# A change to a kernel

A Trainium2 kernel in raw Bass. Each change is traced through the code before it is run; then its result is given, and at the end why.

## The inputs

The reference program's inputs, by name, type and shape:

~~~text
x: float32 [4, 512, 512]
ctx_2048: float32 [4, 1601, 512]
L0_attn_Wi: float32 [512, 512]
L0_attn_Wf: float32 [512, 512]
L0_attn_Wg: float32 [512, 512]
L0_attn_Wo: float32 [512, 512]
L0_attn_gnorm_w: float32 [512]
L0_xattn_Wq: float32 [512, 512]
L0_xattn_Wk: float32 [512, 512]
L0_xattn_Wv: float32 [512, 512]
L0_ffn_w_ln1: float32 [512]
L0_ffn_wq: float32 [512, 512]
L0_ffn_bq: float32 [512]
L0_ffn_wk: float32 [512, 512]
L0_ffn_bk: float32 [512]
L0_ffn_wv: float32 [512, 512]
L0_ffn_bv: float32 [512]
L0_ffn_wo: float32 [512, 512]
L0_ffn_w_ln2: float32 [512]
L0_ffn_w_router: float32 [512, 8]
L0_ffn_w_gate_e: float32 [8, 512, 352]
L0_ffn_w_up_e: float32 [8, 512, 352]
L0_ffn_w_down_e: float32 [8, 352, 512]
L0_ffn_w_sh_gate: float32 [512, 1408]
L0_ffn_w_sh_up: float32 [512, 1408]
L0_ffn_w_sh_down: float32 [1408, 512]
L0_ffn_w_sh_eg: float32 [512, 1]
~~~

## The kernel

This version passes the check below. Parts that the changes do not touch are left out, as marked.

~~~python
import math
from contextlib import ExitStack
import numpy as np
import concourse.bass as bass
from concourse import mybir
F32 = mybir.dt.float32
F32R = mybir.dt.float32r
BF16 = mybir.dt.bfloat16
ALU = mybir.AluOpType
ACT = mybir.ActivationFunctionType
AX_X = mybir.AxisListType.X
P = 128
B, T, H = 4, 512, 512
KC = H // P
TT = T // P
N = 512
XH, XD = 32, 16
CTX = 1601
CT = -(-CTX // P)
# ... lines 20 to 25 left out
NEXP, MI, SI = 8, 352, 1408
IT = [(0, 128), (128, 128), (256, 96)]
# ... lines 28 to 30 left out
UNIT_BUFS = 4
# ... lines 32 to 34 left out
    def done(self, ins):
        ins.then_inc(self.sem, 1)
        self.n += 1
    def wait(self):
        self.eng.wait_ge(self.sem, self.base + self.n)
def apart(eng, sem, value, s_apart):
    eng.wait_ge(sem, value)
# ... lines 42 to 57 stand in the diff
        return got if len(got) > 1 else got[0]
    def clear(self):
        PASSED.extend(self.sems)
    def clear_passed(self):
        if PASSED:
            self.nc.clear_and_free_semaphores(list(PASSED))
            PASSED.clear()
# ... lines 65 to 69 left out
    def tile(self, name, at, *shape, dt=F32):
        assert at % 8 == 0 and at + math.prod(shape) <= self.columns
        return self.nc.alloc_sbuf_tensor_at(f"{self.name}_{name}", [P, *shape], dt, offset=self.offset + 4 * at)[:]
def identities(nc, ident, ident16):
    with ExitStack() as stack:
        s_id = Memory(nc, stack).sem("identity")
        block = stack.enter_context(nc.Block())
# ... lines 77 to 83 left out
def product3(pe, out, lhs_hi, lhs_lo, rhs_hi, rhs_lo, chunks, first=True, last=True):
    terms = [(a, b) for c in range(chunks) for a, b in ((lhs_hi, rhs_hi), (lhs_hi, rhs_lo), (lhs_lo, rhs_hi))]
    for i, (a, b) in enumerate(terms):
        c = i // 3
        mm = pe.matmul(out, a(c), b(c), start=first and i == 0, stop=last and i == len(terms) - 1)
    return mm
# ... lines 90 to 96 left out
class CrossStart:
    LOADED, SPLIT, MEANS, ROOTS = 4, 2, 3, 2
    def __init__(self, E):
        U = KC * H
# ... lines 101 to 107 left out
class LayerNorm:
    STEPS = 3 * TT
    def __init__(self, dve, X, row, tiles, own, s_ve, s_rstd, s_apart, b):
        self.dve, self.X, self.row, self.own, self.b = dve, X, row, own, b
        self.stats, self.mv, self.ve, self.rstd = tiles
        self.s_ve, self.s_rstd, self.s_apart = s_ve, s_rstd, s_apart
    def tile(self, t):
        return one(self.X[:, bass.ds(self.row(t), 1), :])
# ... lines 116 to 139 left out
def hgrn(nc, X, ident, d):
    with ExitStack() as stack:
        m = Memory(nc, stack, "r_")
        U = KC * H
# ... lines 144 to 169 left out
        _, bank = m.banks()
        gate_bank = lambda n, g: bank[(3 * n + g) % 5]
        y_bank, ss_bank = bank[5:7], bank[7]
# ... lines 173 to 178 left out
        s_whi, s_wlo, s_x, s_xhi, s_xlo = m.sem("whi", "wlo", "x", "xhi", "xlo")
# ... lines 180 to 193 left out
        place = lambda n, g: 2 * g + n if n < 2 else 3 * n + g
# ... lines 195 to 197 left out
        def _(sp):
# ... lines 199 to 201 left out
            for i, t in PIECES[2:]:
# ... lines 203 to 206 left out
                if (i, t) == (2, 3):
                    sp.wait_ge(s_xlo0, KC)
                    sp.dma_start(x_raw[:], d["xT"][:, T:2 * T].rearrange("(k p) n -> p k n", p=P)).then_inc(s_x, 16)
# ... lines 210 to 214 left out
            for b in range(1, B):
                if b > 1:
                    sp.wait_ge(s_xlo, b - 1)
                    sp.dma_start(x_raw[:], d["xT"][:, b * T:(b + 1) * T].rearrange("(k p) n -> p k n", p=P)).then_inc(s_x, 16)
# ... lines 219 to 266 left out
        def _(act):
# ... lines 268 to 283 left out
            def split_x(b):
                act.wait_ge(s_x, b * 16)
# ... lines 286 to 288 left out
            def sigmoids(n, js):
                for j in js:
                    g, s = ((0, 1.0), (1, 1.0), (1, -1.0), (2, 1.0))[j]
                    act.wait_ge(s_gate, place(n, g) + 1)
# ... lines 293 to 341 left out
        def _(dve):
# ... lines 343 to 364 left out
            def gated(n):
                q, t = n % 2, n % KC
                dve.wait_ge(s_sig, n * 4 + 1)
                dve.tensor_tensor(v[:], gate_bank(n, 0), sig[:, q, 0, :], ALU.mult).then_inc(s_v, 1)
                dve.wait_ge(s_v, n + 1)
                dve.wait_ge(s_sig, n * 4 + 3)
                own.done(dve.tensor_tensor(v[:], v[:], sig[:, q, 2, :], ALU.mult))
                own.wait()
                if n == B * KC - 1:
                    low_queries(1)
                if n >= 2:
                    dve.wait_ge(s_acc, n - 1)
                dve.tensor_tensor_scan(o[:, q, :], sig[:, q, 1, :], v[:], 0.0, ALU.mult, ALU.add).then_inc(s_o, 1)
                dve.wait_ge(s_sig, n * 4 + 4)
                dve.tensor_tensor(sg[:], gate_bank(n, 2), sig[:, q, 3, :], ALU.mult).then_inc(s_free, 1)
                dve.wait_ge(s_o, n + 1)
                dve.wait_ge(s_free, n + 1)
                if n == 0:
                    dve.wait_ge(s_gw, 16)
                if n >= 2:
                    dve.wait_ge(s_ohi, n - 1)
                dve.scalar_tensor_tensor(og[:, q, :], o[:, q, :], gw[:, t:t + 1], sg[:], ALU.mult, ALU.mult).then_inc(s_og, 1)
# ... lines 387 to 457 left out
        def _(pe):
# ... lines 459 to 482 left out
            def project(b):
# ... lines 484 to 488 left out
                for t in range(TT):
                    last = pe.matmul(ss_bank[:, t:t + 1], sumsq[:, 1, t * P:(t + 1) * P], ones[:], start=t == 0, stop=True, skip_group_check=True)
# ... lines 491 to 541 left out
class Timeline:
# ... lines 543 to 602 left out
    def softmax(self):
# ... lines 604 to 621 left out
        done, line_up = 0, self.QT + self.KU
# ... lines 623 to 677 left out
        for h in range(1, 2 * B):
            last = put_at["T", self.unit_of("KV", h * CT + CT - 1)]
# ... lines 680 to 683 left out
def cross_attention(nc, X, regions, first, begun, ident, d):
# ... lines 685 to 698 left out
    with ExitStack() as stack:
        m = Memory(nc, stack, "c_")
        R, S, A, Q = regions
        sw_hi, sw_lo, h_hi, h_lo, qk_hi, qk_lo = first
        N = Region(nc, m, "N", 2 * UNIT_BUFS * XH)
# ... lines 704 to 741 left out
        psum, bank = m.banks()
# ... lines 743 to 748 left out
        s_put, s_x, s_t, s_q, s_k, s_v = m.sem("put", "x", "t", "q", "k", "v")
# ... lines 750 to 768 left out
        def _(sp):
            def store_keys(piece):
                _, h, first, tiles = line.parts(piece.i)
# ... lines 772 to 830 left out
                    if (piece.kind, piece.i) == ("T", line.unit_of("KV", tile)):
# ... lines 832 to 950 left out
        def _(dve):
# ... lines 952 to 977 left out
            def take(piece, early, units):
# ... lines 979 to 1005 left out
                if piece.kind == "T":
# ... lines 1007 to 1022 left out
                    dve.tensor_tensor(lo, chunks, hi, ALU.subtract).then_inc(s_t, 1)
                if piece.kind == "O":
# ... lines 1025 to 1028 left out
                    dve.tensor_tensor(on, src[:].rearrange("p (q e) -> p q e", e=32)[:, :, 0:XD],
                                      rec[:].unsqueeze(2).to_broadcast([P, TT * HG, XD]), ALU.mult).then_inc(s_o, 1)
# ... lines 1031 to 1034 left out
                if piece.kind == "H":
# ... lines 1036 to 1038 left out
                    dve.scalar_tensor_tensor(h_lo[:, i, :], src[:], w1[:, i:i + 1], h_hi[:, i, :], ALU.mult, ALU.subtract).then_inc(s_hlo, 1)
# ... lines 1040 to 1065 left out
            def self_attention_ahead(j):
# ... lines 1067 to 1073 left out
                if 4 <= j < 7:
                    dve.wait_ge(s_shi, j - 3)
                    dve.tensor_tensor(sw_lo[j - 4], staged[j - 4], sw_hi[j - 4], ALU.subtract).then_inc(s_slo, 1)
# ... lines 1077 to 1080 left out
            dve.sem_inc(s_x, TT)
            dve.sem_inc(s_q, TT)
            dve.sem_inc(s_ms, begun.MEANS)
            dve.sem_inc(s_clo, begun.SPLIT)
            dve.sem_inc(s_wlo, 1)
# ... lines 1086 to 1124 left out
        def _(pe):
            def emptied(piece):
# ... lines 1127 to 1134 left out
                else:
                    pe.wait_ge({"X": s_x, "Q": s_q, "T": s_t, "O": s_o}[piece.kind], piece.nth)
            def put(piece):
# ... lines 1138 to 1142 left out
                if piece.kind == "X":
                    if i >= (B - 1) * TT:
                        pe.wait_ge(s_norm, LayerNorm.STEPS)
                    for c in range(KC):
                        mm = pe.transpose(dst[:, c * P:(c + 1) * P], X[:, i, c * P:(c + 1) * P], ident[:])
                if piece.kind in ("Q", "KV"):
                    buf = line.job_of(piece.kind, i) % 2
                    lhs = (lambda c: c_hi[:, buf, c, :], lambda c: c_lo[:, buf, c, :])
                    if piece.kind == "Q":
                        pe.wait_ge(s_x, i + 1)
# ... lines 1153 to 1213 left out
            pe.sem_inc(s_put, TT)
# ... lines 1215 to 1228 left out
            keep_busy(pe, bank[0], ident, 10)
WR, LG = 72, 16
def first_step(regions):
    R, S, _, Q = regions
# ... lines 1233 to 1237 left out
def experts_input(regions):
    R, _, A, _ = regions
    hi = [R.tile(f"g_hi{b}", 2 * b * KC * T, KC, T, dt=F32R) for b in range(B - 1)] + [A.tile("g_hi", 0, KC, T, dt=F32R)]
    lo = [R.tile(f"g_lo{b}", (2 * b + 1) * KC * T, KC, T, dt=F32R) for b in range(B - 1)] + [A.tile("g_lo", KC * T, KC, T, dt=F32R)]
    return hi, lo
def experts_start(regions):
    S = regions[1]
    at = 2 * KC * MI
    wr = S.tile("wr", at, KC, WR)
    wr_hi, wr_lo = (S.tile(f"wr{i}", at + i * KC * WR, KC, WR, dt=F32R) for i in (1, 2))
    at += 3 * KC * WR
    return S.tile("up_raw", 0, 2, KC, MI), wr, wr_hi, wr_lo, S.tile("logit", at, B * TT, NEXP + 1), S.tile("w2", at + B * TT * (NEXP + 1), KC)
class Item:
# ... lines 1251 to 1256 stand in the diff
TOPS = (1, 3, 4)
BESIDE = T - P
VALUES = (0, 1, 3, 2)
GATED = {(14, 0): ((0, 0), (0, 1)), (14, 1): ((0, 2), (0, 3)), (15, 0): ((1, 1), (1, 2))}
class Steps:
    N = B * KC
    def __init__(self):
        self.items, self.counts, self.spare, self.user = [], {}, 0, {}
# ... lines 1265 to 1267 left out
        for n in range(self.N):
# ... lines 1269 to 1271 left out
            for r in range(NR):
# ... lines 1273 to 1278 left out
                if r < 2 and n + 2 < self.N:
# ... lines 1280 to 1305 left out
        self.last = [self.item("O", B - 1, t) for t in range(TT)]
# ... lines 1307 to 1312 left out
    def item(self, kind, n, i):
        nth = self.counts[kind] = self.counts.get(kind, 0) + 1
        if kind == "G" and n >= B - 2:
            bank = i
        elif kind == "R" and n == B - 1:
            bank = HEADS_AT_ONCE
        else:
            bank = 6 + self.spare % 2
# ... lines 1321 to 1326 left out
def self_attention(nc, X, regions, first, ahead, hx, slots, ident, ident16, d):
# ... lines 1328 to 1331 left out
    STEPS = line.N
    widths = (T, T, T - ROUNDS[2][0] * P)
    with ExitStack() as stack:
        m = Memory(nc, stack, "s_")
        R, S, A, Q = regions
        w_hi, w_lo, h_hi, h_lo, qk_hi, qk_lo = first
        U = Region(nc, m, "U", 8 * KC * MI)
        up_hi, up_lo = (U.tile(f"s_up{i}", i * 4 * KC * MI, 2, 2, KC, MI, dt=F32R) for i in range(2))
# ... lines 1340 to 1343 left out
        (g_hi, g_lo), (up_raw, wr, wr_hi, wr_lo, logit, w2) = ahead
# ... lines 1345 to 1357 left out
        a = U.tile("s_a", AREA + FULL, T)
# ... lines 1359 to 1368 left out
        psum, bank = m.banks()
# ... lines 1370 to 1376 left out
        s_xd, s_uphi, s_uplo = m.sem("xd", "uphi", "uplo")
# ... lines 1378 to 1380 left out
        s_rec, s_a, s_ahi, s_alo, s_taken, s_x1, s_x = m.sem("rec", "a", "ahi", "alo", "taken", "x1", "x")
# ... lines 1382 to 1390 left out
        def _(sp):
# ... lines 1392 to 1397 left out
            for b in range(B):
                if b == 2:
# ... lines 1400 to 1404 left out
                    sp.wait_ge(s_put, line.find("A", STEPS - 1, 1).index + 1)
# ... lines 1406 to 1421 left out
        def _(pool):
# ... lines 1423 to 1445 left out
            for n in range(2, STEPS):
# ... lines 1447 to 1454 left out
                for i in range(2):
                    pool.wait_ge(s_hi, 2 * (n - 2) + i + 1)
                    pool.tensor_tensor(qk_lo[:, n % 2, i], rot[:, i], qk_hi[:, n % 2, i], ALU.subtract).then_inc(s_lo, 1)
# ... lines 1458 to 1465 left out
        def _(act):
            def squares(kind, b, ts):
                u = line.root(kind, b)
                for t in ts:
# ... lines 1470 to 1473 left out
                    if (kind, b) == ("H", B - 1):
                        act.wait_ge(s_norm, LayerNorm.STEPS)
# ... lines 1476 to 1488 left out
            def take(item):
# ... lines 1490 to 1492 left out
                if copied(item):
                    if item.nth > 2:
                        act.wait_ge(s_x, item.nth - 2)
# ... lines 1496 to 1575 left out
        def _(dve):
# ... lines 1577 to 1628 left out
            def maximum(n, r):
# ... lines 1630 to 1634 left out
                for at, t in zip((0, BESIDE), MAXIMA[r]):
                    dve.reduce_max(topx[:, t // 2, t % 2, ::SD], psum[:, 0:HPC, at:at + (t + 1) * P], AX_X).then_inc(s_top, 1)
            def low_output(n):
                dve.wait_ge(s_ahi, n + 1)
                dve.scalar_tensor_tensor(a_lo[:, n % RING, :], a[:], bv[:, n % KC:n % KC + 1], a_hi[:, n % RING, :], ALU.add, ALU.subtract).then_inc(s_alo, 1)
# ... lines 1640 to 1647 left out
            dve.tensor_tensor(w_lo[3], wo_raw, w_hi[3], ALU.subtract).then_inc(s_wlo, 1)
            dve.wait_ge(s_wlo, 1)
            dve.memset(ones, 1.0).then_inc(s_ones, 1)
            for n in range(STEPS):
                b, c = divmod(n, KC)
                if n == STEPS - 2:
                    dve.wait_ge(s_wrhi, 1)
                    dve.tensor_tensor(wr_lo, wr, wr_hi, ALU.subtract).then_inc(s_wr, 1)
# ... lines 1656 to 1692 left out
                if n < STEPS - 1:
                    dve.reciprocal(a[:], sum_bank).then_inc(s_rec, 1)
                    dve.wait_ge(s_rec, n + 1)
                    dve.tensor_tensor(a[:], o_bank, a[:], ALU.mult).then_inc(s_a, 1)
                for item in behind:
                    take(item)
            def last_low(t):
                ts = slice(t * P, (t + 1) * P)
                dve.wait_ge(s_ahi, STEPS + t)
                out = a_lo[:, (STEPS - 1) % RING, ts]
                dve.scalar_tensor_tensor(out, a[:, ts], bv[:, KC - 1:KC], a_hi[:, (STEPS - 1) % RING, ts], ALU.add, ALU.subtract).then_inc(s_alo, 1)
            for t in range(TT):
                ts = slice(t * P, (t + 1) * P)
                dve.reciprocal(a[:, ts], sum_bank[:, ts]).then_inc(s_rec, 1)
                dve.wait_ge(s_rec, STEPS + t)
                dve.tensor_tensor(a[:, ts], o_bank[:, ts], a[:, ts], ALU.mult).then_inc(s_a, 1)
# ... lines 1709 to 1711 left out
            def low_weights(j):
                dve.wait_ge(s_uphi, j + 1)
                dve.tensor_tensor(up_lo[:, 0, j, :, 0:CHUNKS[0] * P], up_raw[:, j, :, 0:CHUNKS[0] * P], up_hi[:, 0, j, :, 0:CHUNKS[0] * P], ALU.subtract).then_inc(s_uplo, 1)
            for item in line.last[0:1] + line.ahead[0:2] + line.last[1:2] + line.ahead[2:4] + line.last[2:3]:
                take(item)
            dve.wait_ge(s_lo, 2 * (STEPS - 2))
            dve.wait_ge(s_st, STEPS * NR)
# ... lines 1719 to 1730 left out
        def _(pe):
            rows = [slice(SD * j, SD * j + SD) for j in range(HPC)]
            def put(item, part=None):
# ... lines 1734 to 1739 left out
                k0, chunks = {None: (0, KC), 0: (0, KC - 1), 1: (KC - 1, 1)}[part]
# ... lines 1741 to 1786 left out
            def maxima(n, r):
                p, ts = n % 2, MAXIMA[r]
                first, wide = ts[0] * P, len(ts)
# ... lines 1790 to 1812 left out
            def weighted(n, r):
                c, b = n % KC, n // KC
                pe.wait_ge(s_ex, n * NR + r + 1)
                if r == 0 and n:
                    pe.wait_ge(s_a, n)
# ... lines 1818 to 1838 left out
            for n in range(STEPS):
                more = n + 1 < STEPS
                for r in range(NR):
# ... lines 1842 to 1858 left out
                    weighted(n, r)
                    if parted:
                        put(parted, 1)
                    for item in late:
# ... lines 1863 to 1870 stand in the diff
                if t < 2:
                    pe.wait_ge(s_xs, line.root("O", B - 1) * TT + t + 1)
                else:
                    pe.wait_ge(s_xd, t - 1)
                for item in line.behind:
# ... lines 1876 to 1881 stand in the diff
TW = 256
PAIRS, SINGLES = 16, 7
HALVES = 2 * PAIRS + SINGLES
NTILES = PAIRS + SINGLES
SLOTS = HALVES * P
def order_of_tiles():
    out, pair = [], 0
    for single in range(SINGLES):
        upto = (single + 1) * PAIRS // SINGLES
        out += [*range(pair, upto), PAIRS + single]
        pair = upto
# ... lines 1893 to 1919 left out
def moe(nc, X, regions, ahead, begun, hx, slots, ident, d, out):
    NR = NEXP + 1
    NI = len(IT)
    NTILE = B * TT
    UNITS = len(CHUNKS)
    passes = schedule()
    NP = len(passes)
    stages = passes[-1].stage + 1
    first = [next(x.p for x in passes if x.stage == w) for w in range(stages)]
# ... lines 1929 to 1935 left out
    parts = lambda w: NI if routed(w) else CHUNKS[unit_of(w)]
# ... lines 1937 to 1940 left out
    with ExitStack() as stack:
        m = Memory(nc, stack, "m_")
        R, S, A, Q = regions
        (h_hi, h_lo), (up_raw, _, _, _, logit, w2) = ahead
        dn_raw, dn_lo = Q.tile("m_dn_raw", 0, NI, H), Q.tile("m_dn_lo", NI * H, NI, H, dt=F32R)
# ... lines 1946 to 1951 stand in the diff
        ring = [dn_raw[:, NI - 1], spare]
        RINGS = len(ring)
        U = Region(nc, m, "U", 8 * KC * MI)
        offset, up_hi, up_lo = begun
        assert U.offset == offset
        sig, act_f = work[:, 0], work[:, 1]
        half = m.sb("half", [P, TT])
        prob = m.sb("prob", [P, NTILE, NEXP])
# ... lines 1960 to 1966 stand in the diff
        few_f = equal_f[:, 2 * NTILES * NEXP:2 * NTILES * NEXP + NEXP * NTILE]
        mask = m.sb("mask", [P, NEXP, NTILE], BF16)
        lower = m.sb("lower", [P, P], BF16)
        ones = m.sb("ones", [P, P], BF16)
# ... lines 1971 to 1974 left out
        at_s += NTILE * NEXP * NEXP // 2
        upto, place = (S.tile(f"m_place{i}", at_s + i * NEXP * NTILE, NEXP * NTILE) for i in range(2))
        at_s += 2 * NEXP * NTILE
        slot_f, chosen = (S.tile(f"m_slot{i}", at_s + i * 2 * NTILE, 2, NTILE) for i in range(2))
        at_s += 4 * NTILE
        mv, ve = S.tile("m_mv", at_s, TT, 2), S.tile("m_ve", at_s + 2 * TT, TT)
        at_s = 2 * KC * T - 2 * NEXP * NTILE
        restart = S.tile("m_restart", at_s, NEXP * NTILE)
        rank = S.tile("m_rank", at_s + NEXP * NTILE, NTILE, NEXP)
        np_e, ns_e, pairs_e, singles_e, pair_at, turn_e, single_at, shift, below = (restart[:, i * NEXP:(i + 1) * NEXP] for i in range(9))
        picked = m.sb("picked", [P, NTILE, NEXP])
        expert = m.sb("expert", [P, NTILES])
        slot = m.sb("slot", [P, 2, NTILE], mybir.dt.int32)
# ... lines 1988 to 1990 left out
        shared_w = m.sb("shared_w", [P, NTILE])
        stats = m.sb("stats", [P, TT, 6])
        rstd = m.sb("rstd", [P, TT])
        shift_n = restart[:, 9 * NEXP:9 * NEXP + TT]
        t_hi, t_lo = ([R.tile(f"m_t{i}{j}", (4 * i + j) * KC * TW, KC, TW, dt=F32R) for i in range(2)] for j in range(2))
        hs = R.tile("m_hs", 2 * KC * TW, 2, TW // P, H)
        ys = R.tile("m_ys", 6 * KC * TW, 2 * TW // P, H)
        cg = hs.rearrange("p a s n -> p (a s) n")
# ... lines 1999 to 2006 stand in the diff
        s_mask, s_pre, s_slot, s_soft = m.sem("mask", "pre", "slot", "soft")
        s_ring, s_scat = m.sem(*[f"ring{i}" for i in range(RINGS)]), m.sem(*[f"scat{i}" for i in range(RINGS)])
        s_up, s_uphi, s_uplo = m.sem("gate_in", "up_in"), m.sem("gate_hi", "up_hi"), m.sem("gate_lo", "up_lo")
# ... lines 2010 to 2012 left out
        s_gu, s_sig, s_t1, s_a, s_ahi, s_alo, s_y, s_x = m.sem("gu", "sig", "t1", "a", "ahi", "alo", "y", "x")
# ... lines 2014 to 2016 left out
        s_shift, s_last, s_scaled = m.sem("shift", "last", "scaled")
        s_ve, s_rstd, s_fin, s_out, s_own2 = m.sem("ve", "rstd", "fin", "out", "own2")
        m.clear_passed()
        block = stack.enter_context(nc.Block())
        @block.sync
        def _(sp):
            def load_half(w, j):
                unit = unit_of(w)
                if w:
                    sp.wait_ge(s_uplo[j], w)
# ... lines 2027 to 2034 left out
            def load_rows(tile):
                if 3 <= tile < NTILES and passes[R0 + tile - 3].turned:
                    sp.wait_ge(s_up_picked[1], 16 * tile)
                if tile == 0:
                    sp.wait_ge(s_gu, 2 * base(R0 - 1))
                    for i in range(RINGS):
                        sp.wait_ge(s_scat[i], 16 * 2 * len(range(i, NTILE, RINGS)))
                elif tile == 1:
                    sp.wait_ge(s_gu, 2 * base(R0 - 1))
# ... lines 2044 to 2082 left out
        def _(pool):
# ... lines 2084 to 2087 left out
            pool.memset(restart[:], 1.0).then_inc(s_const, 1)
# ... lines 2089 to 2097 left out
            pool.memset(restart[:].rearrange("p (e t) -> p e t", e=NEXP)[:, :, 0:1], 0.0).then_inc(s_const, 1)
# ... lines 2099 to 2111 left out
            def pick_up(tile):
                for j in range(2):
                    pool.wait_ge(s_uplo[j], UNITS + tile)
                    pool.indirect_dma_start(up_raw[:, j].rearrange("p k n -> p (k n)"), None, d["up"],
                                            bass.IndirectOffsetOnAxis(up_row[:, j, ORDER[tile]:ORDER[tile] + 1], 0)).then_inc(s_up_picked[j], 16)
            def pick_down(tile):
                pool.wait_ge(s_dnlo, UNITS + tile)
                if tile == 0:
                    for i in range(RINGS):
                        pool.wait_ge(s_scat[i], 16 * 2 * len(range(i, NTILE, RINGS)))
# ... lines 2122 to 2146 left out
        def _(act):
            def split_up(w, j):
# ... lines 2149 to 2152 left out
                if w >= 2:
                    act.wait_ge(s_gu, 2 * base(first[w - 1]))
                act.activation(up_hi[:, w % 2, j, :, 0:cols(w)], up_raw[:, j, :, 0:cols(w)], ACT.Copy).then_inc(s_uphi[j], 1)
            def split_down(w):
                if routed(w):
                    act.wait_ge(s_dn_picked, 16 * (w - UNITS + 1))
                else:
                    act.wait_ge(s_dn, 16 * (w + 1 if w < UNITS else w - NTILES + 1))
                if w:
                    act.wait_ge(s_y, ysub(first[w]))
                act.activation(dn_hi[:, 0:parts(w)], dn_raw[:, 0:parts(w)], ACT.Copy).then_inc(s_dnhi, 1)
            def high_rows(tile):
                if tile >= 2:
                    act.wait_ge(s_gu, 2 * base(R0 + tile - 1))
                if tile == 0:
                    act.wait_ge(s_gu, 2 * base(R0 - 1))
                if tile == 1:
                    act.wait_ge(s_gu, 2 * base(R0))
# ... lines 2171 to 2175 left out
            for j in range(2):
                act.sem_inc(s_uphi[j], 1)
            act.wait_ge(s_mid, 1)
            act.activation(prob[:], prob[:], ACT.Exp).then_inc(s_ex, 1)
            act.activation(shared_w[:].unsqueeze(2), logit[:, :, NEXP:NEXP + 1], ACT.Sigmoid).then_inc(s_sg, 1)
            split_down(0)
            for x in passes:
# ... lines 2183 to 2185 left out
                def sigmoid(i):
                    n, rows = base(p) + i, x.chunks[i][1]
                    act.wait_ge(s_gu, 2 * n + 1)
                    if n:
                        act.wait_ge(s_t1, n)
                    act.activation(sig[0:rows, 0:width], gu_bank[n % 2][0][0:rows, 0:width], ACT.Sigmoid).then_inc(s_sig, 1)
                def high_act(i):
                    n, rows = base(p) + i, x.chunks[i][1]
                    act.wait_ge(s_a, n + 1)
                    if p >= 2:
                        act.wait_ge(s_y, ysub(p - 1))
                    act.activation(a_hi[0:rows, p % 2, i, 0:width], act_f[0:rows, 0:width], ACT.Copy).then_inc(s_ahi, 1)
                def high_turned():
                    act.wait_ge(s_turned, turned_before(p) + 1)
                    act.wait_ge(s_y, ysub(p - 1))
                    act.activation(a_hi[:, p % 2, :, 0:P], gu_bank[base(p) % 2][0][:, 0:NI * P].rearrange("p (i n) -> p i n", i=NI), ACT.Copy).then_inc(s_ahi, 1)
                def results():
                    for s in range(prev.subs):
# ... lines 2204 to 2207 left out
                        act.activation(ys[:, n % NY], y_bank[s], ACT.Copy).then_inc(s_ye, 1)
                fresh = first[w] == p and w + 1 < stages
                single = len(x.chunks) == 1
# ... lines 2211 to 2255 left out
        def _(dve):
            def split_up(w, j):
                dve.wait_ge(s_uphi[j], w + 1)
                dve.tensor_tensor(up_lo[:, w % 2, j, :, 0:cols(w)], up_raw[:, j, :, 0:cols(w)], up_hi[:, w % 2, j, :, 0:cols(w)], ALU.subtract).then_inc(s_uplo[j], 1)
            def split_down(w):
                dve.wait_ge(s_dnhi, w + 1)
                dve.tensor_tensor(dn_lo[:, 0:parts(w)], dn_raw[:, 0:parts(w)], dn_hi[:, 0:parts(w)], ALU.subtract).then_inc(s_dnlo, 1)
            for j in range(2):
                dve.sem_inc(s_uplo[j], 1)
            def gated(x, i, half=None):
                n, rows, width = base(x.p) + i, x.chunks[i][1], x.across
                if half != 1:
                    dve.wait_ge(s_sig, n + 1)
                    if n:
                        dve.wait_ge(s_alo, n)
                        dve.wait_ge(s_ahi, n)
                    dve.tensor_tensor(act_f[0:rows, 0:width], gu_bank[n % 2][0][0:rows, 0:width], sig[0:rows, 0:width], ALU.mult).then_inc(s_t1, 1)
                if half == 0:
                    return
                dve.wait_ge(s_t1, n + 1)
                dve.wait_ge(s_gu, n * 2 + 2)
                dve.tensor_tensor(act_f[0:rows, 0:width], act_f[0:rows, 0:width], gu_bank[n % 2][1][0:rows, 0:width], ALU.mult).then_inc(s_a, 1)
            def low_act(x, i):
                n, rows, width = base(x.p) + i, x.chunks[i][1], x.width
                dve.wait_ge(s_ahi, n + 1)
                dve.tensor_tensor(a_lo[0:rows, x.p % 2, i, 0:width], act_f[0:rows, 0:width], a_hi[0:rows, x.p % 2, i, 0:width], ALU.subtract).then_inc(s_alo, 1)
            def low_turned(x):
                n = base(x.p)
                dve.wait_ge(s_ahi, n + 1)
                dve.tensor_tensor(a_lo[:, x.p % 2, :, 0:P], gu_bank[n % 2][0][:, 0:NI * P].rearrange("p (i n) -> p i n", i=NI),
                                  a_hi[:, x.p % 2, :, 0:P], ALU.subtract).then_inc(s_alo, 1)
# ... lines 2287 to 2289 left out
            dve.tensor_tensor(prob[:], logit[:, :, 0:NEXP], small[:].unsqueeze(2).to_broadcast([P, NTILE, NEXP]), ALU.subtract).then_inc(s_mid, 1)
# ... lines 2291 to 2294 left out
            own.wait()
            own.done(dve.tensor_tensor(prob[:], prob[:], small[:].unsqueeze(2).to_broadcast([P, NTILE, NEXP]), ALU.mult))
            own.wait()
            shape = [P, NTILE, NEXP, NEXP]
# ... lines 2299 to 2331 stand in the diff
                    own.wait()
                    own.done(dve.tensor_reduce(chosen[:, r, :], picked[:], AX_X, ALU.add))
                    own.wait()
            def places():
                each = lambda ap: ap.unsqueeze(2).to_broadcast([P, NEXP, NTILE])
                per_tile = lambda ap: ap.unsqueeze(1).to_broadcast([P, NTILES, NEXP])
                halves = count_f[:].unsqueeze(2).to_broadcast([P, NTILES, NEXP])
                placed = by_expert(place[:])
                behind = few_f
                own.done(dve.tensor_scalar(below, ranks_f[:, 0:NEXP], -float(NEXP), None, ALU.add))
                own.done(dve.tensor_reduce(np_e, few[:, :, 1::2], AX_X, ALU.add))
                own.done(dve.tensor_reduce(ns_e, few[:, :, 0::2], AX_X, ALU.add))
                own.wait()
                own.done(dve.tensor_tensor(ns_e, ns_e, np_e, ALU.subtract))
# ... lines 2346 to 2348 left out
                own.done(dve.tensor_tensor(pair_at, pairs_e, np_e, ALU.subtract))
                own.wait()
                pairs = pairs_e[:, NEXP - 1:NEXP]
                own.done(dve.scalar_tensor_tensor(turn_e, singles_e, pairs, ns_e, ALU.add, ALU.subtract))
                own.wait()
                own.done(dve.tensor_scalar(single_at, turn_e, float(PAIRS), pairs, ALU.min, ALU.max))
# ... lines 2355 to 2398 left out
            def shared_down(x, only=None):
                for t in range(TT) if only is None else (only,):
                    q = x.group * TT + t
                    dve.wait_ge(s_y, ysub(x.p) + t + 1)
                    if t == 0 and x.p > S2:
                        dve.wait_ge(s_cmb, 2 * min(NTILE, (x.p - S2) * MIX))
                    dve.scalar_tensor_tensor(X[:, q, :], y_bank[t], shared_w[:, q:q + 1], X[:, q, :], ALU.mult, ALU.add).then_inc(s_x, 1)
            def low_rows(tile):
                width = passes[R0 + tile].width
                for k in range(KC):
                    dve.wait_ge(s_thi, KC * tile + k // 2 * 2 + 2)
                    dve.scalar_tensor_tensor(t_lo[tile % 2][:, k, 0:width], t_bank[k // 2][:, (k % 2) * TW:(k % 2) * TW + width], w2[:, k:k + 1],
                                             t_hi[tile % 2][:, k, 0:width], ALU.mult, ALU.subtract).then_inc(s_tlo, 1)
            def combine(p, q):
                for r in range(2):
# ... lines 2414 to 2417 left out
                    else:
                        dve.wait_ge(s_x, xsub(p))
                    dve.scalar_tensor_tensor(X[:, q, :], cg[:, c % NY], chosen[:, r, q:q + 1], X[:, q, :], ALU.mult, ALU.add).then_inc(s_cmb, 1)
            for x in passes:
# ... lines 2422 to 2424 left out
                single = len(x.chunks) == 1
# ... lines 2426 to 2435 left out
                if p:
                    gated(x, 0)
                if p and single:
                    low_act(x, 0)
                if fresh:
                    split_up(w + 1, 0)
                if p and not single:
                    low_act(x, 0)
# ... lines 2444 to 2448 left out
                if 0 <= late < NTILE:
                    combine(p, late)
                if p in (S2 + 5, S2 + 7, NP - 1):
                    dve.wait_ge(s_cmb, 2 * min(NTILE, late + 1))
                    if p == NP - 1:
                        dve.wait_ge(s_x, xsub(p))
                    done = norm(2 if p == NP - 1 else (p - S2 - 5) // 2, 0)
                    for t in range(TT):
                        done.statistics(t)
                    done.variances()
                if first[w] == p and w and x.shared:
# ... lines 2460 to 2470 stand in the diff
                    for t in range(TT):
                        dve.sem_inc(s_fin, 1)
                if p == NP - 1:
                    shifts(3)
                if 0 <= late + 1 < NTILE:
                    combine(p, late + 1)
# ... lines 2477 to 2485 stand in the diff
                shared_down(passes[NP - 1], t)
                dve.wait_ge(s_x, xsub(NP - 1) + t + 1)
                final.statistics(t)
            final.variances()
# ... lines 2490 to 2492 left out
        def _(pe):
            def turn(tile):
                if tile < 2:
                    pe.wait_ge(s_x, xsub(R0 - 1 + tile))
# ... lines 2497 to 2505 left out
            def turn_act(n):
                pe.wait_ge(s_a, n + 1)
                for i in range(NI):
                    mm = pe.transpose(gu_bank[n % 2][0][:, i * P:(i + 1) * P], act_f[:, i * P:(i + 1) * P], ident[:])
                mm.then_inc(s_turned, 1)
            def down(x):
                p = x.p
                prev = passes[p - 1] if p else None
                pe.wait_ge(s_alo, base(p + 1))
                pe.wait_ge(s_dnlo, x.stage + 1)
# ... lines 2516 to 2525 stand in the diff
                    for i, (r0, rows) in enumerate(x.inner):
                        for a, w in ((a_hi, dn_hi), (a_hi, dn_lo), (a_lo, dn_hi)):
# ... lines 2528 to 2533 stand in the diff
                    hi, lo = h_hi[x.group], h_lo[x.group]
                else:
                    hi, lo = t_hi[x.tile % 2], t_lo[x.tile % 2]
                    pe.wait_ge(s_tlo, KC * (x.tile + 1))
                for j in range(2):
                    if p:
                        pe.wait_ge(s_uplo[j], w + 1)
                if x.turned:
                    n = base(p)
                    pe.wait_ge(s_a, n - 1)
                    for j in range(2):
                        product3(pe, gu_bank[n % 2][j][:, 0:MI], lambda c: hi[:, c, 0:P], lambda c: lo[:, c, 0:P],
                                 lambda c: up_hi[:, w % 2, j, c, :], lambda c: up_lo[:, w % 2, j, c, :], KC).then_inc(s_gu, 1)
# ... lines 2547 to 2550 left out
                    continue
                for i, (r0, rows) in enumerate(x.chunks):
                    n = base(p) + i
                    if n >= 2:
                        pe.wait_ge(s_a, n - 1)
                        if n - 2 in turned_chunks:
                            pe.wait_ge(s_alo, n - 1)
                    for j in range(2):
                        if n == 0:
                            pe.wait_ge(s_uplo[j], 1)
                        if i == 0 and j == 1 and p and passes[p - 1].turned:
# ... lines 2562 to 2576 stand in the diff
            pe.wait_ge(s_dnlo, x.stage + 1)
            for i, (r0, rows) in enumerate(x.chunks):
                pe.wait_ge(s_alo, base(p) + i + 1)
                for t in range(TT):
                    if i == 0:
                        pe.wait_ge(s_x, xsub(p - 1) + t + 1)
                    ts = slice(t * P, (t + 1) * P)
                    for a, w in ((a_hi, dn_hi), (a_hi, dn_lo), (a_lo, dn_hi)):
                        mm = pe.matmul(y_bank[t], a[0:rows, p % 2, i, ts], w[0:rows, i, :],
                                       start=i == 0 and a is a_hi and w is dn_hi, stop=i == len(x.chunks) - 1 and a is a_lo)
                    if i == len(x.chunks) - 1:
                        mm.then_inc(s_y, 1)
def program(nc, d, out, stop_after=9):
    with ExitStack() as stack:
# ... lines 2591 to 2596 stand in the diff
        identities(nc, ident, ident16)
        begun = hgrn(nc, X, ident, d)
        regions = [Region(nc, m, name, n * KC * H) for name, n in (("R", 6), ("S", 2), ("A", 6), ("Q", 2))]
        first = first_step(regions)
        ahead = experts_input(regions), experts_start(regions)
        if stop_after > 1:
            cross_attention(nc, X, regions, first, begun, ident, d)
        if stop_after > 2:
            hx = nc.dram_tensor("hx", (B * T, H), F32).ap()
            slots = nc.dram_tensor("slots", (SLOTS, H), F32).ap()
            weights = self_attention(nc, X, regions, first, ahead, hx, slots, ident, ident16, d)
# ... lines 2608 to 2611 left out
        block = stack.enter_context(nc.Block())
# ... lines 2613 to 2673 left out
~~~

## The check

Each version is built for the chip and then run in the instruction-level simulator with its race detector on. The run must end, and the outputs must be finite and agree with the reference within bounds. A version can fail by a data race, a semaphore race, a deadlock, NaN or inf, wrong values, a read of memory that it has not written, or a refusal by the build. The simulator fills memory that was never written with NaN and refuses most reads of bytes that still belong to an earlier tile. The race detector takes semaphore waits and drains, with what follows from them, as order. Queue order serves between TensorE's matmuls and transposes, except in the row-tile case below; on another engine it does not order a compute instruction's write after an earlier compute instruction's read, whatever the distance. It also counts as data races, when nothing orders them, two engines on one PSUM bank and 32-partition quadrant, reads included; two matmuls from different row tiles of one tiling mode into one bank and quadrant; and two Pool instructions in which different Q7 cores both read or both write the same 16 partitions, the cores being counted from each operand's start partition. A wait on an engine's compute instruction covers its earlier compute instructions. Most reads of SBUF or PSUM bytes last written under another tensor's name are refused, padding included.

## Change 1, to the kernel above

~~~diff
--- before.py
+++ after.py
@@ -42,16 +42,17 @@
     eng.sem_inc(s_apart, 1)
 def one(ap):
     return ap.rearrange("p o n -> p (o n)")
-PASSED = []
+PASSED, PSUM = [], []
 class Memory:
     def __init__(self, nc, stack, tag=""):
         self.nc, self.stack, self.tag, self.sems = nc, stack, tag, []
         stack.callback(self.clear)
     def sb(self, name, shape, dt=F32):
         return self.stack.enter_context(self.nc.sbuf_tensor(self.tag + name, shape, dt))
+    def whole(self):
+        PSUM[:] = [self.stack.enter_context(self.nc.psum_tensor("psum", [P, 8, N], F32))]
     def banks(self):
-        psum = self.stack.enter_context(self.nc.psum_tensor(self.tag + "psum", [P, 8, N], F32))
-        return psum, [psum[:, i, :] for i in range(8)]
+        return PSUM[0], [PSUM[0][:, i, :] for i in range(8)]
     def sem(self, *names):
         got = [self.nc.alloc_semaphore(self.tag + n) for n in names]
         self.sems += got
@@ -1251,6 +1252,7 @@
     def __init__(self, kind, n, i, index, nth, bank, old):
         self.kind, self.n, self.i, self.index, self.nth, self.bank, self.old = kind, n, i, index, nth, bank, old
 HEADS_AT_ONCE = P // SD
+GATE_BANK = HEADS_AT_ONCE + 1
 ROUNDS = ((0,), (1, 3), (2,))
 MAXIMA = ((3,), (2, 0), (1,))
 NR = len(ROUNDS)
@@ -1863,8 +1865,14 @@
                         put(item)
                 if more:
                     put(line.turn[n + 1])
+            def first_gate(k0):
+                product3(pe, bank[GATE_BANK], lambda k: up_hi[:, 0, 0, k0 + k, 0:P], lambda k: up_lo[:, 0, 0, k0 + k, 0:P],
+                         lambda k: g_hi[0][:, k0 + k, :], lambda k: g_lo[0][:, k0 + k, :], KC // 2, first=k0 == 0, last=k0 > 0)
             for item in line.ahead + line.last + line.between:
                 put(item)
+            pe.wait_ge(s_a, STEPS + TT - 1)
+            pe.wait_ge(s_uplo, 1)
+            first_gate(0)
             for item in line.behind:
                 pe.wait_ge(signal(item.old), item.old.nth)
             for t in range(TT):
@@ -1876,6 +1884,7 @@
                     mm = pe.transpose(bank_of(item)[:, t * P:(t + 1) * P], xs[:, t, item.i * P:(item.i + 1) * P], ident[:])
                     if t == TT - 1:
                         mm.then_inc(s_put, 1)
+            first_gate(KC // 2)
             for item in line.end:
                 put(item)
     return U.offset, up_hi, up_lo
@@ -1946,6 +1955,7 @@
         work = Q.tile("m_work", 2 * NI * H, 2, T)
         at_s, at_a = 2 * KC * MI, 2 * KC * T
         a_hi, a_lo = (A.tile(f"m_a{i}", at_a + i * 2 * NI * T, 2, NI, T, dt=F32R) for i in range(2))
+        above_f = A.tile("m_above", at_a + (2 * NI - 1) * T, T)
         at_a += 4 * NI * T
         dn_hi = A.tile("m_dn_hi", at_a, NI, H, dt=F32R)
         spare = A.tile("m_spare", at_a + NI * H, H)
@@ -1960,7 +1970,7 @@
         small = m.sb("small", [P, NTILE])
         before = m.sb("before", [P, NEXP, NEXP])
         ranks_f = m.sb("ranks_f", [P, 2 * NEXP])
-        above = act_f.bitcast(BF16).rearrange("p (t i j) -> p t i j", t=NTILE, i=NEXP)
+        above = above_f.bitcast(BF16).rearrange("p (t i j) -> p t i j", t=NTILE, i=NEXP)
         equal_f = S.tile("m_equal", at_s, NTILE * NEXP * NEXP // 2)
         equal = equal_f.bitcast(BF16).rearrange("p (t i j) -> p t i j", t=NTILE, i=NEXP)
         compared, matched = (equal_f[:, i * NTILES * NEXP:(i + 1) * NTILES * NEXP].rearrange("p (j e) -> p j e", e=NEXP) for i in range(2))
@@ -1999,8 +2009,8 @@
         NY = 2 * TW // P
         _, bank = m.banks()
         s_apart = m.sem("apart")
-        gu_bank = [(bank[0], bank[1]), (bank[2], bank[3])]
-        y_bank = bank[4:8]
+        gu_bank = [(bank[GATE_BANK], bank[0]), (bank[2], bank[3])]
+        y_bank = [bank[4], bank[1], bank[6], bank[7]]
         pre_bank, tot_bank = bank[6], bank[7]
         t_bank = [bank[6], bank[7]]
         s_const, s_ex, s_mid, s_sg, s_placed = m.sem("const", "ex", "mid", "sg", "placed")
@@ -2299,33 +2309,36 @@
             pi, pj = prob[:].unsqueeze(3).to_broadcast(shape), prob[:].unsqueeze(2).to_broadcast(shape)
             dve.wait_ge(s_const, 12)
             own.done(dve.tensor_tensor(above, pj, pi, ALU.is_gt))
+            gated(passes[0], 0)
             own.done(dve.tensor_tensor(equal, pj, pi, ALU.is_equal))
+            low_act(passes[0], 0)
+            split_down(0)
             own.wait()
             own.done(dve.tensor_tensor(equal, equal, before[:].unsqueeze(1).to_broadcast(shape), ALU.mult))
+            gated(passes[0], 1)
             own.wait()
             own.done(dve.tensor_tensor(above, above, equal, ALU.add))
+            low_act(passes[0], 1)
             own.wait()
             own.done(dve.tensor_reduce(rank[:], above, AX_X, ALU.add))
             own.wait()
             dve.tensor_scalar(mask[:].rearrange("p e t -> p t e"), rank[:], 2.0, None, ALU.is_lt).then_inc(s_mask, 1)
-            gated(passes[0], 0)
-            low_act(passes[0], 0)
-            split_down(0)
             own.done(dve.tensor_copy(count_f[:], count_i[:]))
             own.done(dve.tensor_copy(part_f[:], part_i[:]))
             own.done(dve.tensor_copy(ranks_f[:], ranks_i))
             by_expert = lambda ap: ap.rearrange("p (e t) -> p e t", e=NEXP)
-            dve.wait_ge(s_pre, 2)
-            own.done(dve.tensor_tensor_scan(upto[:], restart[:], tot_bank[:, 0:P], 0.0, ALU.mult, ALU.add))
-            own.wait()
-            own.done(dve.tensor_tensor(place[:], upto[:], tot_bank[:, 0:P], ALU.subtract))
-            total = by_expert(upto[:])[:, :, NTILE - 1]
             few = few_f.rearrange("p (e k) -> p e k", e=NEXP)
-            start = ranks_f[:].unsqueeze(1).to_broadcast([P, NEXP, 2 * NEXP])
-            own.done(dve.scalar_tensor_tensor(few, start, float(P), total.unsqueeze(2).to_broadcast([P, NEXP, 2 * NEXP]), ALU.mult, ALU.is_lt))
-            own.wait()
-            dve.tensor_tensor(place[:], place[:], pre_bank[:, 0:P], ALU.add).then_inc(s_placed, 1)
-            dve.wait_ge(s_placed, 1)
+            def counts():
+                dve.wait_ge(s_pre, 2)
+                own.done(dve.tensor_tensor_scan(upto[:], restart[:], tot_bank[:, 0:P], 0.0, ALU.mult, ALU.add))
+                own.wait()
+                own.done(dve.tensor_tensor(place[:], upto[:], tot_bank[:, 0:P], ALU.subtract))
+                total = by_expert(upto[:])[:, :, NTILE - 1]
+                start = ranks_f[:].unsqueeze(1).to_broadcast([P, NEXP, 2 * NEXP])
+                own.done(dve.scalar_tensor_tensor(few, start, float(P), total.unsqueeze(2).to_broadcast([P, NEXP, 2 * NEXP]), ALU.mult, ALU.is_lt))
+                own.wait()
+                dve.tensor_tensor(place[:], place[:], pre_bank[:, 0:P], ALU.add).then_inc(s_placed, 1)
+                dve.wait_ge(s_placed, 1)
             def shares():
                 for r in range(2):
                     own.done(dve.scalar_tensor_tensor(picked[:], rank[:], float(r), prob[:], ALU.is_equal, ALU.mult))
@@ -2460,11 +2473,11 @@
                     split_down(w)
                 if p + 1 < NP and not passes[p + 1].shared:
                     low_rows(passes[p + 1].tile)
-                if not single:
+                if not single and p:
                     gated(x, 1)
                 if not x.shared:
                     split_down(w)
-                if not single:
+                if not single and p:
                     low_act(x, 1)
                 if p in (S2 + 5, S2 + 7):
                     done.scale()
@@ -2477,9 +2490,10 @@
                 if len(x.chunks) > 2:
                     gated(x, 2)
                     low_act(x, 2)
-                if p == 0:
+                if p == 1:
+                    counts()
                     places()
-                if p == 1:
+                if p == 2:
                     shares()
             final = norm(passes[NP - 1].group, -TT)
             for t in range(TT):
@@ -2516,10 +2530,11 @@
                 for t in range(x.subs):
                     ts = slice(t * P, (t + 1) * P)
                     if prev is None:
-                        if t >= 2:
-                            pe.wait_ge(s_placed, 1)
+                        pass
                     elif prev.shared:
                         pe.wait_ge(s_x, xsub(p - 1) + t + 1)
+                        if p == 1 and t >= 2:
+                            pe.wait_ge(s_placed, 1)
                     elif t < prev.subs:
                         pe.wait_ge(s_ye, esub(p - 1) + t + 1)
                     k = 0
@@ -2528,6 +2543,7 @@
                             mm = pe.matmul(y_bank[t], a[0:rows, p % 2, i, ts], w[0:rows, i, :], start=k == 0, stop=k == 3 * len(x.inner) - 1)
                             k += 1
                     mm.then_inc(s_y, 1)
+            pe.sem_inc(s_gu, 1)
             for x in passes:
                 p, w = x.p, x.stage
                 if x.shared:
@@ -2562,15 +2578,18 @@
                             turn_act(n - 1)
                         if i == 1 and j == 1 and p + 1 < NP and not passes[p + 1].shared:
                             turn(passes[p + 1].tile)
+                        if n == 0 and j == 0:
+                            continue
                         product3(pe, gu_bank[n % 2][j][0:rows, 0:x.width],
                                  lambda c: up_hi[:, w % 2, j, c, r0:r0 + rows], lambda c: up_lo[:, w % 2, j, c, r0:r0 + rows],
                                  lambda c: hi[:, c, 0:x.width], lambda c: lo[:, c, 0:x.width], KC).then_inc(s_gu, 1)
                     if i == 0 and p:
                         down(passes[p - 1])
                     if i == 1:
-                        if p == 0:
+                        if p == 1:
                             pe.wait_ge(s_mask, 1)
                             pe.wait_ge(s_const, 12)
+                            pe.wait_ge(s_x, TT)
                             pe.matmul(pre_bank[:, 0:P], lower[:], mask[:].rearrange("p e t -> p (e t)"), start=True, stop=True).then_inc(s_pre, 1)
                             pe.matmul(tot_bank[:, 0:P], ones[:], mask[:].rearrange("p e t -> p (e t)"), start=True, stop=True).then_inc(s_pre, 1)
             x, p = passes[NP - 1], NP - 1
@@ -2591,6 +2610,7 @@
         m = Memory(nc, stack)
         stack.callback(nc.all_engine_barrier)
         stack.callback(m.clear_passed)
+        m.whole()
         X = m.sb("X", [P, B * TT, H])
         ident = m.sb("ident", [P, P])
         ident16 = m.sb("ident16", [P, P], BF16)
~~~

### Trace

1. Hunks in order.
- `Memory.whole()` allocates one PSUM tensor "psum" [128, 8, 512] for the program, and `banks()` returns it to every phase.
- `GATE_BANK = HEADS_AT_ONCE + 1`.
- Self-attention PE: `first_gate(0)` behind `s_a` and `s_uplo` waits, `first_gate(KC // 2)` after the transposes. Both write `bank[GATE_BANK]` and read `up_hi/up_lo[:, 0, 0]` and `g_hi[0]/g_lo[0]`.
- moe: new tile `m_above` in region A, and `above` moves onto it from `act_f`.
- `gu_bank[0] = (bank[GATE_BANK], bank[0])`, `y_bank = [4, 1, 6, 7]`.
- DVE: `gated`/`low_act` of chunks 0 and 1 of pass 0 are interleaved with the ranking. The prefix work becomes `counts()`. `counts()` and `places()` run at p == 1, `shares()` at p == 2.
- PE `down`: the `s_placed` wait moves to p == 1, t >= 2. `pe.sem_inc(s_gu, 1)` replaces product (n=0, j=0). The pre/tot matmuls move to p == 1 behind `s_x >= TT`.
- `program` calls `m.whole()`.

2. PSUM space. Each phase took all 8 banks of 512 fp32 before, and now one such tensor lives throughout. The total is unchanged. The shared name also lets moe read what self-attention wrote.

3. Value of GATE_BANK. `SD` is not printed. Spare items use `6 + self.spare % 2`, "R" with `n == B - 1` uses `HEADS_AT_ONCE`, and `y_bank` gives up bank 5 for bank 1. These fit HEADS_AT_ONCE = 4 and GATE_BANK = 5. The moe banks are then gu (5, 0), (2, 3) and y 4, 1, 6, 7, all eight distinct.

4. Is bank 5 free at `first_gate(0)`? The final loop increments `s_a` once per t after STEPS − 1 = 15 earlier increments, giving 16..19, and `STEPS + TT - 1` = 19. That increment sits on the last DVE instruction that reads `o_bank`, after the last read of `sum_bank`. The lines that place `o_bank` and `sum_bank` are left out. No printed item uses bank 5, so the transposes between the two halves (banks 0..3) cannot clear its written bits. The group has start=True only at k0 = 0 and stop only at k0 = 2, with chunks k = 0,1 and then 2,3.

5. Operands of `first_gate`. `s_uplo >= 1` is `low_weights(0)`, which waits `s_uphi >= 1`, so `up_hi` and `up_lo` for j = 0 are both covered. The writers of `g_hi[0]` and `g_lo[0]`, and the place where `low_weights(0)` is called, are left out. A missing order or a cycle through `s_put` cannot be tested from the printed lines. `first_gate(2)` carries no increment. moe's ACT reads bank 5 after `s_gu >= 1`, which is a sequencer increment in a new Block. The passing code already seeds `s_uphi` and `s_uplo` this way, so the block boundary carries this order, and its mechanism is not printed.

6. `s_gu` count. The value 1 comes from `sem_inc`. Product (0,1) gives 2, (1,0) gives 3 and (1,1) gives 4, so every `2n+1` and `2n+2` wait keeps its meaning.

7. `above_f` address. `at_a` = 4096 and the offset is 4096 + 5·512 = 6656, for 512 columns. `a_hi` is [2, 3, 512] at 4096, so this is exactly `a_hi[:, 1, 2, :]`. Size: 16·8·8 bf16 = 512 words, which fits. DVE writes all of it with `is_gt` before any read. ACT next writes those bytes in `high_act(2)` of an odd pass, behind `s_a >= n+1` from a `gated` that DVE issues after `tensor_reduce(rank, above)`. A wait on a DVE instruction covers its earlier ones, so that write follows the read. PE reads only rows and columns that `high_act` rewrote under the `m_a0` name.

8. DVE interleave. `gated(passes[0], 0)` waits `s_sig >= 1`, `s_t1 >= 1` and `s_gu >= 2`, none of which depends on `s_mask`. `gated(·,1)` waits `s_alo >= 1` and `s_ahi >= 1` before overwriting `act_f`. ACT's order of sigmoid(1) and high_act(0) is left out, but DVE keeps the relative order gated0, low0, split_down(0), gated1, low1. The `own.wait()` calls still separate the ranking steps, and `above` no longer aliases `act_f`. In the loop, `and p` removes the duplicates at p = 0, so the `s_a` and `s_alo` counts are unchanged.

9. Banks 6 and 7 at the pre/tot matmuls. PE order in pass 1 is chunk 0, `down(0)`, chunk 1, then pre/tot. `down(0)` writes y banks 4, 1, 6, 7 with no wait for `prev is None`, and nothing in moe has touched them before. `shared_down(pass 0)` reads them and raises `s_x` to 1..4, so `s_x >= TT` orders pre/tot after the reads of banks 6 and 7. A cycle would need DVE to reach `counts()` before `shared_down(0)`. `counts()` is the last printed item of p == 1, and the call of `shared_down` lies in left-out lines earlier in the loop body. If pass 1 has a third chunk, PE reaches it after pre/tot, which need only `s_x` and `s_mask`.

10. Banks 6 and 7 after `counts()`. `down(1)` runs in pass 2, and for t = 2, 3 it waits `s_placed >= 1`. That increment is on the last PSUM read in `counts()`, and it covers the scan and the subtract on `tot_bank`. The `elif prev.shared` branch holds for p = 1 because prev is pass 0. `turn` also writes banks 6 and 7 through `t_bank`. Its printed wait `s_x >= xsub(R0 - 1 + tile)` comes from DVE instructions later than `counts()` when R0 > 2. R0 is not printed, but shared passes run over four groups and several units.

11. Delayed `places()` and `shares()`. The slots now arrive one pass later. The printed Pool and SP consumers wait on their own semaphores (`s_scat`, `s_uplo`, `s_gu`). `s_slot` waits are left out. A cycle is possible only if a PE or ACT step of pass 1 or 2 waits on routed data. `chosen` is first read in `combine`, at passes around S2, on the same engine after `own.wait()`. `pick_down(0)` overwrites `dn_raw` after the `s_scat` waits. The ring tile `dn_raw[:, NI - 1]` is used by the scatters, and the printed `split_down` reads only `0:parts(w)`. Whether a shared unit with three parts overlaps the later scatter window cannot be settled from the printed lines.

12. Bank 1 as `y_bank[1]` and bank 0 as the up bank are distinct from every gu bank. The waits are indexed by t and n, not by bank number, so they follow the renaming. `gated` takes one PSUM input per instruction.

13. Weighing. No printed line yields a certain fault. The possible faults, in order of meeting, are an unordered read of `g_hi[0]`/`g_lo[0]` or a late access to bank 5 in `first_gate`, then a cycle or race from the later `places()`. The riskiest new access is the write of bank 5 in self-attention, which `pe.wait_ge(s_a, STEPS + TT - 1)` closes against the last DVE reads. The reuse of banks 6 and 7 is closed by `s_x >= TT` and `s_placed >= 1`. The forecast is a pass, with a data race as the likeliest alternative.

Verdict before the run: it passes the check (chance of passing: 62 in 100).

### Result

The version passed the check.

## Why change 1 passed

A near version read memory that it had not written, or went out of bounds:

~~~text
RuntimeError: Attempt to read data for psum tensor m_psum (id: 4) accessed memory that's potentially conflicting with
  - s_psum (line 53, 
~~~

From that version to this one:

~~~diff
--- before.py
+++ after.py
@@ -43,5 +43,5 @@
 def one(ap):
     return ap.rearrange("p o n -> p (o n)")
-PASSED = []
+PASSED, PSUM = [], []
 class Memory:
     def __init__(self, nc, stack, tag=""):
@@ -50,7 +50,8 @@
     def sb(self, name, shape, dt=F32):
         return self.stack.enter_context(self.nc.sbuf_tensor(self.tag + name, shape, dt))
+    def whole(self):
+        PSUM[:] = [self.stack.enter_context(self.nc.psum_tensor("psum", [P, 8, N], F32))]
     def banks(self):
-        psum = self.stack.enter_context(self.nc.psum_tensor(self.tag + "psum", [P, 8, N], F32))
-        return psum, [psum[:, i, :] for i in range(8)]
+        return PSUM[0], [PSUM[0][:, i, :] for i in range(8)]
     def sem(self, *names):
         got = [self.nc.alloc_semaphore(self.tag + n) for n in names]
@@ -2610,4 +2611,5 @@
         stack.callback(nc.all_engine_barrier)
         stack.callback(m.clear_passed)
+        m.whole()
         X = m.sb("X", [P, B * TT, H])
         ident = m.sb("ident", [P, P])
~~~

The weak place is `bank[GATE_BANK]`, the one bank whose data crosses a phase boundary. `first_gate` writes it in self-attention. moe skips its own product with `if n == 0 and j == 0: continue`, and reads the bank as `gu_bank[0][0]` in `sigmoid` and `gated`.

The deciding rule comes from the check: most reads of SBUF or PSUM bytes last written under another tensor's name are refused. `whole()` allocates one tensor "psum", `banks()` returns `PSUM[0]` to every phase, and `m.whole()` runs in `program` before any phase. Writer and reader therefore share a name.

In the near version, `banks()` still allocated `self.tag + "psum"`, so the write went to `s_psum` and the read came from `m_psum`, the two tensors in the message. The message names no instruction. The first reader is likely ACT's `sigmoid` behind `s_gu >= 1`.

The per-phase `banks()` also stands in the passing kernel. There moe's own `product3` wrote `gu_bank[0][0]`, then `bank[0]`, under `m_psum` before any read.

The Trainium skill, "PSUM — Partial Sum Buffer", states that PSUM data persists and that the written-bits belong to the physical memory. Both tensors span all 8 banks, so the refusal is likely the checker's alone; not run on a chip.

The trace in hindsight. The forecast was right. Step 2 decided it: "The shared name also lets moe read what self-attention wrote", which is exactly what the near version lacked. The last step named the write of bank 5 as riskiest, not this cross-phase read.

Step 9 is false in two details: `places()` follows `counts()` at p == 1, so `counts()` is not the last printed item, and the pre/tot matmuls also wait `pe.wait_ge(s_const, 12)`. Step 12 is false as worded: bank 0 is itself `gu_bank[0][1]`, and it is distinct only from the other gu banks and the y banks. None of these changes the verdict.

Step 3 inferred GATE_BANK = 5 without `SD`. Steps 4, 5, 9, 10 and 11 rested on left-out lines. For the simulator, the pass settles the order of `g_hi[0]`/`g_lo[0]` before `first_gate`, the freedom of the gate bank, the order across the block boundary behind `pe.sem_inc(s_gu, 1)`, and the absence of a cycle or ring overlap from the later `places()`.

To carry over. When a matmul moves into an earlier phase and its PSUM result is read in a later one, check that both phases address the bank through the same tensor, not through per-phase allocations of the same bytes.
